# A change to a kernel

A Trainium2 kernel in raw Bass. Each change is traced through the code before it is run; then its result is given, and at the end why.

## The inputs

The reference program's inputs, by name, type and shape:

~~~text
x: float32 [8, 256, 1024]
ctx_4096: float32 [8, 256, 1024]
L0_xattn_Wq: float32 [1024, 1024]
L0_xattn_bq: float32 [1024]
L0_xattn_Wk: float32 [1024, 1024]
L0_xattn_bk: float32 [1024]
L0_ffn_gate_q: int32 [3584, 1024]
L0_ffn_gate_absmax: float32 [57344]
L0_ffn_up_q: int32 [3584, 1024]
L0_ffn_up_absmax: float32 [57344]
L0_ffn_down_q: int32 [1024, 3584]
L0_ffn_down_absmax: float32 [57344]
~~~

## The kernel

This version passes the check below. Parts that the changes do not touch are left out, as marked.

~~~python
from contextlib import ExitStack
import numpy as np
import concourse.bass as bass
from concourse import mybir
ALU = mybir.AluOpType
ACT = mybir.ActivationFunctionType
AX = mybir.AxisListType
F32 = mybir.dt.float32
F16 = mybir.dt.float16
BF16 = mybir.dt.bfloat16
I32 = mybir.dt.int32
P = 128
BANK = 512
BATCH, SEQ, DIM = 8, 256, 1024
HID = 3584
QBLOCK = 64
TOK = BATCH * SEQ
KT = DIM // P
NT = TOK // P
TB = SEQ // P
CH = HID // P
KB = DIM // QBLOCK
MB = HID // QBLOCK
EPS = 1e-5
SCORE_SCALE = float(DIM) ** -0.5
X_SCALE = 1024.0
W_SCALE = 1024.0
# ... lines 28 to 32 left out
P_SCALE = 1024.0
TINY = 1e-15
RSQRT_SEED = 0x5F3759DF
# ... lines 36 to 51 stand in the diff
EVENTS = 12
PERIODS = CH // 2
FIRST_UNITS = 4
UNITS = 6 * CH
LEAD = 2
NBLK = TOK // BANK
Q_RING, P_RING, T_RING = 3, 3, 2
ROW_BANK, COL_BANK = 4, 3
EARLY_UNITS = 3
def unit_of(p, e):
    u = FIRST_UNITS + EVENTS * p + e
    if e < 4:
        return u, 2 * p + 1, (e // 2, e % 2)
    if e < 6:
        return u, 2 * p, (2, e - 4)
    if e < 10:
        return u, 2 * p + 2, ((e - 6) // 2, e % 2)
    return u, 2 * p + 1, (2, e - 10)
# ... lines 70 to 77 left out
def wait(eng, sem, count):
    if not isinstance(count, int) or count > 0:
        eng.wait_ge(sem, count)
PARTS = ((0, 0), (0, 1), (1, 0))
def rsqrt(nc, out, var, guess, tmp, link):
# ... lines 83 to 85 left out
    for _ in range(NEWTON_STEPS):
# ... lines 87 to 90 left out
    yield link(nc.vector.tensor_scalar(out, out, X_SCALE, None, ALU.mult))
class Shared:
    pass
class Units:
    def __init__(self, nc, stack):
        def sb(name, shape, dt):
            return stack.enter_context(nc.sbuf_tensor(name, shape, dt))
# ... lines 98 to 110 stand in the diff
        self.s_wlo = sem("s_wlo")
def load_unit(nc, eng, un, t, u, ring, chunk, kind):
    mat, half = kind
    if mat < 2:
        src = (t.gate_q, t.up_q)[mat][bass.ds(chunk * P, P), half * BANK:(half + 1) * BANK]
        eng.dma_start(un.q[:, ring, :], src).then_inc(un.s_q[ring], 16)
    else:
# ... lines 118 to 158 stand in the diff
    dve.wait_ge(un.s_whi, u + 1)
    nc.vector.scalar_tensor_tensor(out=un.halves[:, ring, 1, :], in0=un.w[:, slot, :], scalar=1.0, in1=un.halves[:, ring, 0, :],
                                   op0=ALU.mult, op1=ALU.subtract).then_inc(un.s_wlo, 1)
def turn_unit(nc, sp, un, u, ring, dst):
    sp.wait_ge(un.s_wlo, u + 1)
    sp.dma_start(dst.rearrange("p a k m -> p (a k) m"), un.halves[:, ring, :, :].rearrange("p a c -> p (a c)"),
                 transpose=True).then_inc(un.s_turned[ring], 16)
def turned_count(u):
    return 16 * (u // T_RING + 1)
def xattn_ffn_kernel(nc, x, ctx, Wq, bq, Wk, bk, gate_q, gate_absmax, up_q, up_absmax, down_q, down_absmax, out):
    with ExitStack() as whole:
        def sb(name, shape, dt):
            return whole.enter_context(nc.sbuf_tensor(name, shape, dt))
# ... lines 172 to 174 left out
        t.gate_absmax, t.up_absmax, t.down_absmax = gate_absmax, up_absmax, down_absmax
# ... lines 176 to 178 left out
        t.y = sb("y", [P, NT, DIM], F32)
        t.xT = sb("xT", [P, NBLK, 2, KT, BANK], F16)
        t.ident = sb("ident", [P, P], F32)
        t.sg = sb("sg", [P, CH, KB], F32)
        t.su = sb("su", [P, CH, KB], F32)
        t.sd = sb("sd", [P, KT, MB], F32)
        t.gate_out = sb("gate_out", [P, CH], F32)
        t.up_out = sb("up_out", [P, CH], F32)
        t.y_out = sb("y_out", [P, 1], F32)
        t.mv = sb("mv", [P, NT, 2], F32)
        t.rstd = sb("rstd", [P, NT], F32)
# ... lines 190 to 192 left out
        t.ps = whole.enter_context(nc.psum_tensor("ps", [P, 8, BANK], F32))
        un = Units(nc, whole)
# ... lines 195 to 212 left out
def prepare(nc, t, un):
    with ExitStack() as st:
        def sb(name, shape, dt):
            return st.enter_context(nc.sbuf_tensor(name, shape, dt))
        def sem(name):
            return st.enter_context(nc.semaphore(name))
        ps, y = t.ps, t.y
        HALVES = DIM // BANK
# ... lines 221 to 225 left out
        wq = t.xT[:, 0:2].rearrange("p n a k t -> p (n a k t)").bitcast(F32).rearrange("p (k d) -> p k d", k=KT)
# ... lines 227 to 235 left out
        w_in = sb("w_in", [P, 2], F32)
        Sg = sb("Sg", [P, CH], F32)
        Su = sb("Su", [P, CH], F32)
        Rs = sb("Rs", [P, CH], F32)
        wmax = sb("wmax", [P, 3, KT], F32)
        top = sb("top", [P, 5], F32)
        topall = sb("topall", [P, 5], F32)
# ... lines 243 to 249 stand in the diff
            return place.bitcast(F16).rearrange("p (a d) -> p a d", a=2)
        s_split_hi, s_split_lo, s_xsum, s_mean, s_xdev = (sem(n) for n in ("s_split_hi", "s_split_lo", "s_xsum", "s_mean", "s_xdev"))
        A_IN_2 = A_BOUND / (DIM * W_BOUND * W_BOUND)
        s_w = [sem(f"s_w{k}") for k in range(KT)]
# ... lines 254 to 260 stand in the diff
        with nc.Block() as block:
            @block.sync
            def _(sp):
                for k in range(KT):
                    rows = slice(k * P, (k + 1) * P)
                    sp.dma_start(wq[:, k, :], t.Wq[rows, :]).then_inc(s_w[k], 16)
                    sp.dma_start(wk[:, k, 0:BANK], t.Wk[rows, 0:BANK]).then_inc(s_w[k], 16)
                for k in range(KT):
                    sp.dma_start(wk[:, k, BANK:DIM], t.Wk[k * P:(k + 1) * P, BANK:DIM]).then_inc(s_wk2[k], 16)
                for n in range(XQ):
                    tiles = slice(n * NT // XQ, (n + 1) * NT // XQ)
                    sp.dma_start(y[:, tiles, :], t.x_t[:, tiles, :]).then_inc(s_x[n], 16)
                sp.dma_start(t.sg[:, :, :], t.gate_absmax.rearrange("(c p b) -> p c b", p=P, b=KB)).then_inc(s_abs, 16)
                sp.dma_start(t.su[:, :, :], t.up_absmax.rearrange("(c p b) -> p c b", p=P, b=KB)).then_inc(s_abs, 16)
                sp.dma_start(t.sd[:, :, :], t.down_absmax.rearrange("(k p b) -> p k b", p=P, b=MB)).then_inc(s_abs, 16)
                sp.wait_ge(s_split_used, 3)
                sp.dma_start(t.keys[:, :, :], t.ctx_t[0]).then_inc(s_keys, 16)
            @block.scalar
            def _(act):
                act.dma_start(bqk[:, 0, :], t.bq.rearrange("(k p) -> p k", p=P),
                              allow_slow_non_contiguous=True).then_inc(s_b, 16)
                act.dma_start(bqk[:, 1, :], t.bk.rearrange("(k p) -> p k", p=P),
                              allow_slow_non_contiguous=True).then_inc(s_b, 16)
                for n, chunk, kind in first:
                    load_unit(nc, act, un, t, n, n % Q_RING, chunk, kind)
                def x_sum(i):
                    if i % (NT // XQ) == 0:
                        act.wait_ge(s_x[i * XQ // NT], 16)
                    wait(act, s_xsum, i)
# ... lines 290 to 294 left out
                def hi_parts(h, scale):
                    for n, i in enumerate(BANKS):
                        act.wait_ge(s_acc, h * KT + n + 1)
                        nc.scalar.activation(t.A[:, 0, i, h * BANK:(h + 1) * BANK], ps[:, i, :], ACT.Copy,
                                             scale=scale).then_inc(s_ahi, 1)
# ... lines 300 to 302 left out
                for k in range(KT):
                    wait(act, s_split_lo, k)
                    wait(act, s_rows, k)
                    nc.scalar.activation(wq16(k)[:, 0, :], wq[:, k, :], ACT.Copy, scale=w_in[:, 0:1])
                    nc.scalar.activation(wk16(k)[:, 0, :], wk[:, k, BANK:DIM], ACT.Copy, scale=w_in[:, 1:2]).then_inc(s_split_hi, 1)
# ... lines 308 to 314 left out
                            x_square(i)
                for i in range(4 * (KT - SPLITS_FIRST), NT):
# ... lines 317 to 323 stand in the diff
                nc.gpsimd.memset(t.ident[:, :], 0.0).then_inc(s_id, 1)
                nc.gpsimd.memset(ones[:, :], 1.0).then_inc(s_id, 1)
                pool.wait_ge(s_id, 2)
                nc.gpsimd.affine_select(out=t.ident[:, :], in_=t.ident[:, :], compare_op=ALU.not_equal, fill=1.0, base=0,
                                        pattern=[[-1, P]], channel_multiplier=1).then_inc(s_id, 1)
                pool.wait_ge(s_top, 1)
# ... lines 330 to 338 stand in the diff
            def _(pe):
                for k in range(KT):
                    pe.wait_ge(s_w[k], 32)
                    for i in BANKS:
                        last = nc.tensor.matmul(ps[:, i, :], wq[:, k, i * P:(i + 1) * P], wk[:, k, 0:BANK], start=k == 0, stop=k == KT - 1)
# ... lines 344 to 360 left out
                pe.wait_ge(s_sums, 1)
# ... lines 362 to 367 left out
            def _(dve):
                done = [0]
                def link(op):
                    done[0] += 1
                    op.then_inc(s_self, 1)
                    dve.wait_ge(s_self, done[0])
# ... lines 374 to 379 left out
                def bias_sums(k):
                    for j, wt in enumerate((wq, wk)):
# ... lines 382 to 384 left out
                        else:
                            link(nc.vector.scalar_tensor_tensor(out=sums[:, j, :], in0=wt[:, k, :], scalar=b, in1=sums[:, j, :],
                                                                op0=ALU.mult, op1=ALU.add))
                def unit_scales():
                    dve.wait_ge(s_abs, 48)
                    for n, (S, s) in enumerate(((Sg, t.sg), (Su, t.su))):
                        link(nc.vector.tensor_reduce(S[:, :], s[:, :, :], axis=AX.X, op=ALU.max, apply_absolute_value=True))
                        link(nc.vector.tensor_scalar(S[:, :], S[:, :], TINY, None, ALU.max))
                        link(nc.vector.reciprocal(Rs[:, :], S[:, :]))
# ... lines 394 to 401 stand in the diff
                    nc.vector.tensor_scalar(top[:, 1:2], top[:, 1:2], TINY, None, ALU.max).then_inc(s_top, 1)
                def down_scales():
                    dve.wait_ge(s_topall, 2)
                    link(nc.vector.reciprocal(rtop[:, 0:2], topall[:, 0:2]))
                    nc.vector.tensor_scalar(t.up_out[:, :], Su[:, :], rtop[:, 0:1], H_BOUND_SCALE / (X_SCALE * W_SCALE),
                                            ALU.mult, ALU.mult)
                    nc.vector.tensor_scalar(t.sd[:, :, :], t.sd[:, :, :], rtop[:, 1:2], W_SCALE, ALU.mult, ALU.mult)
                    link(nc.vector.tensor_scalar(t.y_out[:, :], topall[:, 0:1], topall[:, 1:2], None, ALU.mult))
                    nc.vector.tensor_scalar(t.y_out[:, :], t.y_out[:, :], 1.0 / (H_BOUND_SCALE * W_SCALE), None, ALU.mult)
                for k in range(KT):
                    dve.wait_ge(s_w[k], 32)
                    nc.vector.tensor_reduce(wmax[:, 0, k:k + 1], wq[:, k, :], axis=AX.X, op=ALU.max, apply_absolute_value=True)
                    nc.vector.tensor_reduce(wmax[:, 1, k:k + 1], wk[:, k, 0:BANK], axis=AX.X, op=ALU.max, apply_absolute_value=True)
                for k in range(KT):
                    dve.wait_ge(s_wk2[k], 16)
                    last = nc.vector.tensor_reduce(wmax[:, 2, k:k + 1], wk[:, k, BANK:DIM], axis=AX.X, op=ALU.max,
                                                   apply_absolute_value=True)
# ... lines 419 to 421 left out
                dve.wait_ge(s_b, 32)
                nc.vector.tensor_reduce(top[:, 4:5], bqk[:, 0, :], axis=AX.X, op=ALU.max, apply_absolute_value=True)
                nc.vector.tensor_scalar(top[:, 2:4], top[:, 2:4], TINY, None, ALU.max).then_inc(s_top, 1)
# ... lines 425 to 435 left out
                for k in range(KT):
# ... lines 437 to 445 left out
                    if k == SPLITS_FIRST:
                        dve.wait_ge(s_xsum, NT)
                        nc.vector.tensor_scalar(t.mv[:, :, 0], xsum[:, :], 1.0 / DIM, None, ALU.mult)
# ... lines 449 to 456 stand in the diff
                dve.wait_ge(s_keys, 16)
                nc.vector.tensor_reduce(t.kmax[:, :], t.keys[:, :, :], axis=AX.XY, op=ALU.max,
                                        apply_absolute_value=True).then_inc(s_kmax, 1)
                dve.wait_ge(s_xdev, NT)
                link(nc.vector.tensor_scalar(t.mv[:, :, 1], xdev[:, :], 1.0 / DIM, None, ALU.mult))
                for _ in rsqrt(nc, t.rstd[:, :], t.mv[:, :, 1], t.guess[:, :], t.var[:, :], link):
# ... lines 463 to 467 left out
def attend(nc, t, un):
    with ExitStack() as st:
        def sb(name, shape, dt):
            return st.enter_context(nc.sbuf_tensor(name, shape, dt))
        def sem(name):
            return st.enter_context(nc.semaphore(name + "_a"))
# ... lines 474 to 490 left out
        mx, row, top, neg = (sb(n, [P, TB], F32) for n in ("mx", "row", "top_s", "neg"))
        stats = sb("stats2", [P, TB, 2, 6], F32)
        s_keys = sem("s_keys")
        s_kmax, s_kall, s_kin, s_khi, s_klo, s_ktlo, s_rlo, s_ptlo, s_out = (
            sem(n) for n in ("s_kmax", "s_kall", "s_kin", "s_khi", "s_klo", "s_ktlo", "s_rlo", "s_ptlo", "s_attout"))
        s_xn, s_dot, s_t, s_xhi, s_xlo, s_kev, s_r, s_rev, s_scores, s_neg, s_probs = (
            sem(n) for n in ("s_xn", "s_dot", "s_t", "s_xhi", "s_xlo", "s_kev", "s_r", "s_rev", "s_scores", "s_neg", "s_probs"))
        s_pt, s_ptev, s_att, s_y, s_bn, s_stats, s_ln, s_bias, s_self = (
            sem(n) for n in ("s_pt", "s_ptev", "s_att", "s_y", "s_bn", "s_stats", "s_ln", "s_bias", "s_self"))
        HALVES = DIM // BANK
        XG = TB * HALVES
# ... lines 502 to 509 left out
        def unit_dest(u):
            return un.wgu[:, 0, u // 2, u % 2]
# ... lines 512 to 518 stand in the diff
            if isinstance(b, int) and b == BATCH:
                return yn[:, i % 2, cols], [t.xT[:, 0, part, 4 * h:4 * h + 4, i * P:(i + 1) * P] for part in range(2)]
            return xn[:, i, cols], [xnT[:, part, 4 * h:4 * h + 4, i * P:(i + 1) * P] for part in range(2)]
        def batches(eng_loop, step):
            step(0, 0)
            with eng_loop(0, (BATCH - 2) // 2) as j:
# ... lines 525 to 527 left out
        with nc.Block() as block:
            @block.sync
            def _(sp):
                def load(b, parity):
                    sp.wait_ge(s_ktlo, XG * b)
                    sp.dma_start(keys[:, :, :], t.ctx_t[bass.ds(b, 1)].rearrange("o p t d -> p (o t) d")).then_inc(s_keys, 16)
                for u, chunk, kind in later[:Q_RING]:
                    load_unit(nc, sp, un, t, u, u % Q_RING, chunk, kind)
                for u in range(EARLY_UNITS):
                    turn_unit(nc, sp, un, u, u % T_RING, unit_dest(u))
                with nc.sync.Fori(0, (BATCH - 2) // 2) as j:
                    load(2 * j + 1, 1)
                    load(2 * j + 2, 0)
                for u, chunk, kind in later[Q_RING:]:
                    sp.wait_ge(un.s_act, OPS * (u - Q_RING + 1))
                    load_unit(nc, sp, un, t, u, u % Q_RING, chunk, kind)
                load(BATCH - 1, 1)
                turn_unit(nc, sp, un, EARLY_UNITS, EARLY_UNITS % T_RING, unit_dest(EARLY_UNITS))
            @block.gpsimd
            def _(pool):
                def reduce_max(b):
                    pool.wait_ge(s_kmax, b)
                    nc.gpsimd.tensor_tensor(spare[:, :], kmax[:, :], kmax[:, :], ALU.subtract)
                    nc.gpsimd.partition_all_reduce(kall[:, :], kmax[:, :], P, bass.bass_isa.ReduceOp.max).then_inc(s_kall, 1)
                def step(b, parity):
                    first = isinstance(b, int) and b == 0
                    for o in range(KT):
                        pool.wait_ge(s_rev, KT * b + o + 1)
                        nc.gpsimd.tensor_tensor(RT[:, 1, o, :], R32[:, o % R_RING, :], RT[:, 0, o, :], ALU.subtract).then_inc(s_rlo, 1)
                        if o in SCALE_AT[1::2]:
                            i = (o - SCALE_AT[0]) // 2
# ... lines 559 to 569 stand in the diff
            @block.tensor
            def _(pe):
# ... lines 572 to 582 left out
                def finish(b, parity):
                    pe.wait_ge(s_ptlo, b + 1)
                    pe.wait_ge(s_klo, TB * (b + 1))
                    for i in range(TB):
                        for h in range(HALVES):
# ... lines 588 to 590 left out
                            todo = [(k, a, c) for k in range(TB) for a, c in PARTS]
# ... lines 592 to 601 left out
                def turn_x(b, g):
                    if not isinstance(b, int) or b > 0:
                        pe.wait_ge(s_xn, TB * (b - 1) + g // HALVES + 1)
                    if g >= 2:
                        pe.wait_ge(s_xlo, XG * b + g - 1)
                    elif not isinstance(b, int) or b > 0:
                        pe.wait_ge(s_ktlo, XG * b + g - 1)
                    turn(g % 2, x_group(b, g)[0])
                def turn_keys(b, g):
                    if g % HALVES == 0:
                        pe.wait_ge(s_khi, TB * b + g // HALVES + 1)
                    if g < 2:
                        pe.wait_ge(s_xlo, XG * b + XG + g - 1)
                    else:
                        pe.wait_ge(s_ktlo, XG * b + g - 1)
                    turn(g % 2, keys[:, g // HALVES, g % HALVES * BANK:(g % HALVES + 1) * BANK])
                def step(b, parity):
                    first = isinstance(b, int) and b == 0
# ... lines 620 to 659 left out
            def _(act):
                def x_hi(b, g):
                    act.wait_ge(s_t, 2 * XG * b + g + 1)
                    if isinstance(b, int) and b == BATCH and g == 0:
                        act.wait_ge(s_klo, TB * BATCH)
                    nc.scalar.copy(x_group(b, g)[1][0], ps[:, g % 2, :].rearrange("p (k t) -> p k t", k=4)).then_inc(s_xhi, 1)
                def step(b, parity):
                    first = isinstance(b, int) and b == 0
                    last_one = isinstance(b, int) and b == BATCH - 1
                    for o in range(KT):
                        act.wait_ge(s_r, KT * b + o + 1)
                        wait(act, s_rlo, KT * b + o - R_RING + 1)
                        nc.scalar.activation(R32[:, o % R_RING, :], ps[:, 2 + o % 2, 0:SEQ], ACT.Identity, scale=t.a_out[:, 0:1],
                                             bias=t.query_col[:, o:o + 1])
                        nc.scalar.activation(RT[:, 0, o, :], ps[:, 2 + o % 2, 0:SEQ], ACT.Identity, scale=t.a_out[:, 0:1],
                                             bias=t.query_col[:, o:o + 1]).then_inc(s_rev, 1)
                        if o in SCALE_AT:
# ... lines 677 to 680 left out
                            else:
                                nc.scalar.activation(keys[:, i, :], keys[:, i, :], ACT.Copy, scale=k_in[:, 0:1]).then_inc(s_khi, 1)
                        if o == PROBS_AT and not first:
                            turned_probs(b - 1)
                        if o == PROBS_AT and first:
                            for u in range(2, EARLY_UNITS):
                                split_hi(nc, act, un, u, u % P_RING, u % T_RING, turned_count(u))
                        if o in KEYS_AT:
                            g = o - KEYS_AT[0]
                            i, h = g // HALVES, g % HALVES
                            act.wait_ge(s_t, 2 * XG * b + XG + g + 1)
# ... lines 692 to 700 stand in the diff
                    for g in range(len(X_FINISH)):
                        x_hi(b + 1, g)
                    for i in range(TB):
                        x_hi(b + 1, len(X_FINISH) + i)
                        act.wait_ge(s_neg, TB * b + i + 1)
                        nc.scalar.activation(probs[:, i, :], ps[:, 4 + i, 0:SEQ], ACT.Exp, bias=neg[:, i:i + 1],
                                             scale=exp_out[:, parity:parity + 1], accum_out=sums[:, i:i + 1]).then_inc(s_probs, 1)
                def turned_probs(b):
                    act.wait_ge(s_pt, b + 1)
                    nc.scalar.activation(probsT[:, 0, :, :].rearrange("p k t -> p (k t)"), ps[:, 4, :], ACT.Copy,
                                         scale=P_SCALE).then_inc(s_ptev, 1)
# ... lines 712 to 722 left out
            def _(dve):
                LINKS = 6 * TB + 2
                seen = [0]
                def link(b, op):
                    seen[0] += 1
                    op.then_inc(s_self, 1)
                    dve.wait_ge(s_self, LINKS * b + seen[0])
# ... lines 730 to 734 left out
                def normalise(b):
                    for i in range(TB):
                        dve.wait_ge(s_t, 2 * XG * (b - 1) + HALVES * (i + 1))
# ... lines 738 to 742 left out
                def bias_dots(b, parity):
                    for i in range(TB):
                        if not isinstance(b, int) or b > 0:
                            dve.wait_ge(s_xn, TB * (b - 1) + i + 1)
                        wait(dve, s_dot, TB * b + i)
# ... lines 748 to 760 left out
                def key_max(b):
                    dve.wait_ge(s_keys, 16 * b)
                    nc.vector.tensor_reduce(kmax[:, :], keys[:, :, :], axis=AX.XY, op=ALU.max,
                                            apply_absolute_value=True).then_inc(s_kmax, 1)
# ... lines 765 to 806 left out
                def residual(b, parity):
                    for i in range(TB):
                        for h in range(HALVES):
# ... lines 810 to 812 left out
                            nc.vector.scalar_tensor_tensor(out=tile, in0=ps[:, 6 + n % 2, :], scalar=rsum[:, parity, i:i + 1],
                                                           in1=tile, op0=ALU.mult, op1=ALU.add).then_inc(s_y, 1)
                            if n in X_FINISH:
                                x_lo(b + 2, X_FINISH.index(n))
                def scales_of_most():
                    dve.wait_ge(s_stats, BATCH - 2)
# ... lines 819 to 824 left out
                def statistics(b):
# ... lines 826 to 831 left out
                    nc.vector.tensor_copy(t.all_stats[:, bass.ds(TB * b, TB), :, :], stats[:, :, :, :]).then_inc(s_stats, 1)
                def step(b, parity):
                    first = isinstance(b, int) and b == 0
# ... lines 835 to 841 left out
                    if last_one:
                        split_lo(nc, dve, un, EARLY_UNITS, EARLY_UNITS % P_RING, EARLY_UNITS % T_RING)
                        scales_of_most()
                        normalise_y(0)
                        normalise_y(1)
                    elif not first:
# ... lines 848 to 854 stand in the diff
                                pass
                        keys_lo(b, g)
                        if first and g == 0:
                            dve.wait_ge(s_bias, 1)
                            bias_dots(0, 0)
                        if first and g == 1:
# ... lines 861 to 895 left out
                for n in range(ATT):
                    i, h = n // HALVES, n % HALVES
                    cols = slice(h * BANK, (h + 1) * BANK)
                    dve.wait_ge(s_att, ATT * (BATCH - 1) + n + 1)
# ... lines 900 to 905 left out
def feed_forward(nc, t, un):
    with ExitStack() as st:
        def sb(name, shape, dt):
            return st.enter_context(nc.sbuf_tensor(name, shape, dt))
        def sem(name):
            return st.enter_context(nc.semaphore(name + "_f"))
# ... lines 912 to 919 left out
        s_xn, s_xt, s_xhi, s_xlo, s_g, s_u, s_silu, s_h, s_hhi, s_hlo, s_down, s_y, s_out, s_gate, s_self = (
            sem(n) for n in names)
        HALVES = DIM // BANK
# ... lines 923 to 926 left out
        XG = HALVES * NT // NBLK
        def weights_of(chunk_odd, down_parity, kind):
            mat, half = kind
# ... lines 930 to 940 left out
        def ahead(p, e, lead=LEAD):
            return (p, e + lead) if e + lead < EVENTS else (p + 1, e + lead - EVENTS)
        def exists(p, e):
            if isinstance(p, int) and p >= PERIODS:
                return False
            return has_unit(p, e)
        def count(p, e):
            u = FIRST_UNITS + EVENTS * p + e
            return u - 4 if isinstance(p, int) and p == PERIODS - 1 and e >= 10 else u
        def periods(eng_loop, period):
            period(0, 0)
            with eng_loop(0, (PERIODS - 2) // 2) as j:
                period(2 * j + 1, 1)
                period(2 * j + 2, 0)
# ... lines 955 to 960 stand in the diff
            return t.xT[:, n, part, 4 * half:4 * half + 4, i * P:(i + 1) * P]
        def next_x(p, e):
            return range((e + 1) * XG, (e + 2) * XG) if isinstance(p, int) and p == 0 and e < NBLK - 1 else ()
        with nc.Block() as block:
            @block.sync
            def _(sp):
                def load(u, ring, pair, chunk, kind):
                    if kind != (2, 0):
                        sp.wait_ge(un.s_act, OPS * (u + pair - Q_RING + 1))
                    load_unit(nc, sp, un, t, u, ring, chunk, kind)
                def load_of(p, e):
                    _, chunk, kind = unit_of(p, e)
                    u = count(p, e)
                    if not exists(p, e - 1) and kind == (2, 0):
                        sp.wait_ge(un.s_act, OPS * (u - Q_RING + 1))
                    load(u, slot_number(u, e) % Q_RING, e in (3, 9), chunk, kind)
                def turn(p, parity, e):
                    first = isinstance(p, int) and p == 0
                    if e == 0 and not first:
                        sp.wait_ge(s_u, NBLK * 2 * p)
                    if e == 6:
                        sp.wait_ge(s_u, NBLK * (2 * p + 1))
                    if e == 10 and not first:
                        sp.wait_ge(s_down, OUT * p)
# ... lines 985 to 997 left out
                for tiles in STORES:
                    sp.wait_ge(s_y, OUT * (PERIODS - 1) + (start + tiles) * HALVES)
                    sp.dma_start(t.out_t[:, start:start + tiles, :], y[:, start:start + tiles, :]).then_inc(s_out, 16)
                    start += tiles
# ... lines 1002 to 1012 stand in the diff
                    pool.wait_ge(s_hhi, b + 1)
                    cols = slice(n * BANK, (n + 1) * BANK)
                    s = slot_of(odd, parity)
# ... lines 1016 to 1038 stand in the diff
                    if not isinstance(u, int):
                        t_count = t_count + 16 * (EVENTS // T_RING) * p
                    split_hi(nc, act, un, u, k % P_RING, k % T_RING, t_count)
                def silu(p, e):
# ... lines 1043 to 1045 left out
                    wait(act, s_hlo, b - 1)
                    if e == 0:
                        act.wait_ge(s_gate, p + 1)
                    nc.scalar.activation(act_buf[:, n % 2, :], ps[:, 2 + n % 2, :], ACT.Silu,
                                         scale=gate_now[:, odd:odd + 1]).then_inc(s_silu, 1)
                def hidden_hi(p, parity, e):
                    odd, n = block_of(p, e)
                    act.wait_ge(s_h, NBLK * (2 * p + odd) + n + 1)
                    nc.scalar.copy(h[:, slot_of(odd, parity), 0, n * BANK:(n + 1) * BANK], act_buf[:, n % 2, :]).then_inc(s_hhi, 1)
# ... lines 1055 to 1076 stand in the diff
                def norm(i):
                    wait(dve, s_xt, HALVES * (i - 1) - XG)
                    nc.vector.tensor_scalar(xn[:, i % 2, :], y[:, i, :], t.mv[:, i, 0:1], t.rstd[:, i:i + 1],
                                            ALU.subtract, ALU.mult).then_inc(s_xn, 1)
                def x_lo(n):
                    dve.wait_ge(s_xhi, n - XG + 1)
# ... lines 1083 to 1095 left out
                def add_down(p, n):
# ... lines 1097 to 1099 left out
                    nc.vector.scalar_tensor_tensor(out=y[:, i, cols], in0=ps[:, 6 + n % 2, :], scalar=t.y_out[:, 0:1],
                                                   in1=y[:, i, cols], op0=ALU.mult, op1=ALU.add).then_inc(s_y, 1)
                def period(p, parity):
                    wait(dve, s_silu, 2 * NBLK * p)
                    nc.vector.tensor_copy(gate_now[:, :], t.gate_out[:, bass.ds(2 * p, 2)]).then_inc(s_gate, 1)
                    for e in range(EVENTS):
                        if exists(p, e):
                            weights_lo(p, e)
                        p2, e2 = ahead(p, e)
# ... lines 1109 to 1115 stand in the diff
                                    for _ in late:
                                        pass
                                norm(n // HALVES + 1)
                            x_lo(n)
                            next(todo, None)
                            for _, _ in zip(range(LATE_STEPS), late):
                                pass
                        if down_of(p, e) is not None:
                            for n in range(OUT // 4):
                                add_down(p - 1, down_of(p, e) * OUT // 4 + n)
                                next(todo, None)
                        for _ in todo:
# ... lines 1128 to 1131 left out
                def link(op):
                    seen[0] += 1
                    op.then_inc(s_self, 1)
                    dve.wait_ge(s_self, seen[0])
# ... lines 1136 to 1152 left out
            def _(pe):
# ... lines 1154 to 1159 left out
                def turn_x(n):
                    pe.wait_ge(s_xn, (n - XG) // HALVES + 1)
                    wait(pe, s_xlo, n - XG - 1)
# ... lines 1163 to 1166 left out
                def gate_up(p, e):
# ... lines 1168 to 1170 left out
                    groups = iter(next_x(p, e))
# ... lines 1172 to 1182 left out
                def down(p, parity, n):
# ... lines 1184 to 1186 left out
                    todo = [(s, a, c) for s in (slot_of(0, parity), slot_of(1, parity)) for a, c in PARTS]
# ... lines 1188 to 1222 left out
def kernel(**inputs):
# ... lines 1224 to 1226 left out
    arrays, args = {}, []
    for name in _INS:
        a = np.ascontiguousarray(inputs[name])
        arrays[f"in_{name}"] = a
        args.append(nc.dram_tensor(f"in_{name}", a.shape, mybir.dt.from_np(a.dtype), kind="ExternalInput").ap())
    args.append(nc.dram_tensor("out_0", (BATCH, SEQ, DIM), F32, kind="ExternalOutput").ap())
# ... lines 1233 to 1235 left out
~~~

## The check

Each version is built for the chip and then run in the instruction-level simulator with its race detector on. The run must end, and the outputs must be finite and agree with the reference within bounds. A version can fail by a data race, a semaphore race, a deadlock, NaN or inf, wrong values, a read of memory that it has not written, or a refusal by the build. The simulator fills memory that was never written with NaN and refuses most reads of bytes that still belong to an earlier tile.

## Change 1, to the kernel above

~~~diff
--- before.py
+++ after.py
@@ -36,16 +36,18 @@
 NEWTON_STEPS = 3
 ZERO_CODE = 7.0
 FACTORS = [
-    (0.16843146085739136, -2.5078866481781006, 0.005980083718895912),
-    (0.16843146085739136, -1.8140839338302612, 0.1702844202518463),
-    (0.16843146085739136, -2.2222657203674316, 0.07722912728786469),
-    (0.16843144595623016, -0.31645941734313965, 0.07142763584852219),
-    (0.16843146085739136, -0.7382349967956543, 0.15366360545158386),
-    (0.16843147575855255, -1.310221791267395, 0.17072737216949463),
-    (0.16843146085739136, -0.024128910154104233, 0.005195258650928736),
+    ([(0.13333334028720856, -0.6359373331069946), (1.0, -1.8498919010162354)], -3.845786255654402),
+    ([(0.13333334028720856, -0.42463418841362), (1.0, -1.6254229545593262)], 0.47254418803059156),
+    ([(0.13333332538604736, -0.8548705577850342), (1.0, -0.7889454364776611), (1.0, -0.2129720002412796)], 0.16474547817920235),
+    ([(0.13333334028720856, -1.0502116680145264), (1.0, -1.040198802947998), (0.7122480869293213, -0.3756430447101593)],
+     -0.29121193344383817),
 ]
+SQUARES = [(0, 0), (1, 0), (0, 1), (1, 1), (2, 0), (3, 0), (2, 1), (3, 1), (2, 2), (3, 2)]
+READY = [max(n for n, (f, _) in enumerate(SQUARES) if f == i) + 1 for i in range(len(FACTORS))]
 NF = len(FACTORS)
-OPS = NF + 1
+OPS = len(SQUARES)
+STEPS = NF + 1
+SQ_RING = 4
 GU_EVENT = {0: (0, 0), 1: (0, 1), 2: (0, 2), 3: (0, 3), 8: (1, 0), 9: (1, 1), 10: (1, 2), 11: (1, 3)}
 FIRST_GU_EVENT = {0: (0, 0), 1: (0, 1), 2: (0, 2), 3: (0, 3), 4: (1, 0), 6: (1, 1), 8: (1, 2), 10: (1, 3)}
 DOWN_EVENT = {4: 0, 5: 1, 6: 2, 7: 3}
@@ -98,13 +100,12 @@
         def sem(name):
             return stack.enter_context(nc.semaphore(name))
         self.q = sb("q", [P, Q_RING, BANK], I32)
-        self.sq = sb("sq", [P, 2, BANK], F32)
+        self.sq = sb("sq", [P, SQ_RING, BANK], F32)
         self.w = sb("w", [P, P_RING, BANK], F32)
         self.halves = sb("halves", [P, T_RING, 2, BANK], F16)
         self.wgu = sb("wgu", [P, 2, 2, 2, 2, 4, P], F16)
         self.s_q = [sem(f"s_q{i}") for i in range(Q_RING)]
         self.s_act = sem("s_act")
-        self.s_scaled = sem("s_scaled")
         self.s_fac = sem("s_fac")
         self.s_turned = [sem(f"s_turned{i}") for i in range(T_RING)]
         self.s_whi = sem("s_whi")
@@ -118,41 +119,42 @@
         src = t.down_q.rearrange("(k p) (c m) -> p k c m", p=P, m=P)[:, 4 * half:4 * half + 4, bass.ds(chunk, 1), :]
         src = src.rearrange("p k o m -> p k (o m)")
         eng.dma_start(un.q[:, ring, :].rearrange("p (k m) -> p k m", k=4), src).then_inc(un.s_q[ring], 16)
-def scale_unit(nc, pool, un, t, u, slot, chunk, kind):
+def look_up(nc, act, un, u, ring, q_count, ops):
+    for i in ops:
+        f, level = SQUARES[i]
+        a, b = FACTORS[f][0][level]
+        place = un.sq[:, f % SQ_RING, :]
+        if i == 0:
+            act.wait_ge(un.s_q[ring], q_count)
+        if level == 0:
+            wait(act, un.s_fac, STEPS * (u - 1) + f + 2)
+            nc.scalar.activation(place, un.q[:, ring, :], ACT.Square, bias=b, scale=a).then_inc(un.s_act, 1)
+        else:
+            act.wait_ge(un.s_act, OPS * u + SQUARES.index((f, level - 1)) + 1)
+            nc.scalar.activation(place, place, ACT.Square, bias=b, scale=a).then_inc(un.s_act, 1)
+def factors(nc, dve, un, t, u, slot, ring, q_count, chunk, kind):
     mat, half = kind
-    pool.wait_ge(un.s_act, OPS * u + 1)
     if mat < 2:
-        tile = un.w[:, slot, :].rearrange("p (b j) -> p b j", j=QBLOCK)
+        shape = dict(rearrange_str="p (b j) -> p b j", j=QBLOCK)
         s = (t.sg, t.su)[mat][:, bass.ds(chunk, 1), half * KB // 2:(half + 1) * KB // 2]
         s = s.rearrange("p o b -> p (o b)").rearrange("p (b j) -> p b j", j=1).broadcast_to([P, KB // 2, QBLOCK])
     else:
-        tile = un.w[:, slot, :].rearrange("p (k b j) -> p k b j", k=4, j=QBLOCK)
+        shape = dict(rearrange_str="p (k b j) -> p k b j", k=4, j=QBLOCK)
         s = t.sd[:, 4 * half:4 * half + 4, bass.ds(chunk * 2, 2)]
         s = s.rearrange("p k (b j) -> p k b j", j=1).broadcast_to([P, 4, 2, QBLOCK])
-    nc.gpsimd.tensor_tensor(tile, tile, s, ALU.mult).then_inc(un.s_scaled, 1)
-def look_up(nc, act, un, u, slot, ring, q_count, even, ops):
-    for i in ops:
-        if i == 0:
-            act.wait_ge(un.s_q[ring], q_count)
-            wait(act, un.s_wlo, u - P_RING + 1)
-            nc.scalar.activation(un.w[:, slot, :], un.q[:, ring, :], ACT.Copy, bias=-ZERO_CODE).then_inc(un.s_act, 1)
-        else:
-            wait(act, un.s_fac, NF * u + i - 2)
-            a, b, _ = FACTORS[i - 1]
-            nc.scalar.activation(un.sq[:, (i - even) % 2, :], un.q[:, ring, :], ACT.Square, bias=b,
-                                 scale=a).then_inc(un.s_act, 1)
-def factors(nc, dve, un, u, slot, even):
+    dve.wait_ge(un.s_q[ring], q_count)
+    wait(dve, un.s_wlo, u - P_RING + 1)
+    nc.vector.scalar_tensor_tensor(out=un.w[:, slot, :].rearrange(**shape), in0=un.q[:, ring, :].rearrange(**shape), scalar=-ZERO_CODE,
+                                   in1=s, op0=ALU.add, op1=ALU.mult).then_inc(un.s_fac, 1)
+    yield
     for i in range(NF):
-        if i == 0:
-            dve.wait_ge(un.s_scaled, u + 1)
-        else:
-            dve.wait_ge(un.s_fac, NF * u + i)
-        dve.wait_ge(un.s_act, OPS * u + i + 2)
-        nc.vector.scalar_tensor_tensor(out=un.w[:, slot, :], in0=un.sq[:, (i + 1 - even) % 2, :], scalar=FACTORS[i][2],
+        dve.wait_ge(un.s_fac, STEPS * u + i + 1)
+        dve.wait_ge(un.s_act, OPS * u + READY[i])
+        nc.vector.scalar_tensor_tensor(out=un.w[:, slot, :], in0=un.sq[:, i % SQ_RING, :], scalar=FACTORS[i][1],
                                        in1=un.w[:, slot, :], op0=ALU.add, op1=ALU.mult).then_inc(un.s_fac, 1)
         yield
 def split_hi(nc, act, un, u, slot, ring, t_count):
-    act.wait_ge(un.s_fac, NF * (u + 1))
+    act.wait_ge(un.s_fac, STEPS * (u + 1))
     wait(act, un.s_turned[ring], t_count - 16)
     nc.scalar.copy(un.halves[:, ring, 0, :], un.w[:, slot, :]).then_inc(un.s_whi, 1)
 def split_lo(nc, dve, un, u, slot, ring):
@@ -243,7 +245,7 @@
         rtop = sb("rtop", [P, 4], F32)
         sums = un.wgu[:, 1, :, :, :, :, :].rearrange("p m h a k c -> p (m h a k c)").bitcast(F32).rearrange("p (m d) -> p m d", m=2)
         def wq16(k):
-            place = un.sq[:, :, :].rearrange("p a b -> p (a b)") if k == 0 else wq[:, k - 1, :]
+            place = un.sq[:, 0:2, :].rearrange("p a b -> p (a b)") if k == 0 else wq[:, k - 1, :]
             return place.bitcast(F16).rearrange("p (a d) -> p a d", a=2)
         def wk16(k):
             place = un.w[:, P_RING - 1, :] if k == 0 else wk[:, k - 1, BANK:DIM]
@@ -254,7 +256,7 @@
         s_wk2 = [sem(f"s_wk2{k}") for k in range(KT)]
         s_x = [sem(f"s_x{k}") for k in range(XQ)]
         s_split_used, s_keys, s_kmax, s_rows = (sem(n) for n in ("s_split_used", "s_keys", "s_kmax", "s_rows"))
-        s_b, s_abs, s_id, s_scales, s_sums = (sem(n) for n in ("s_b", "s_abs", "s_id", "s_scales", "s_sums"))
+        s_b, s_abs, s_id, s_sums = (sem(n) for n in ("s_b", "s_abs", "s_id", "s_sums"))
         s_acc, s_ahi, s_alo, s_top, s_topall, s_ain, s_self = (
             sem(n) for n in ("s_acc", "s_ahi", "s_alo", "s_top", "s_topall", "s_ain", "s_self"))
         first = [(n, 0, (n // 2, n % 2)) for n in range(EARLY_UNITS)]
@@ -317,7 +319,7 @@
                     x_square(i)
                 act.wait_ge(s_split_used, 1)
                 for n, chunk, kind in first:
-                    look_up(nc, act, un, n, n % P_RING, n % Q_RING, 16 * (n // Q_RING + 1), n % 2 == 0, range(OPS))
+                    look_up(nc, act, un, n, n % Q_RING, 16 * (n // Q_RING + 1), range(OPS))
                 hi_parts(1, A_IN_2)
             @block.gpsimd
             def _(pool):
@@ -330,9 +332,6 @@
                 nc.gpsimd.partition_all_reduce(topall[:, 2:5], top[:, 2:5], P, bass.bass_isa.ReduceOp.max).then_inc(s_topall, 1)
                 pool.wait_ge(s_top, 2)
                 nc.gpsimd.partition_all_reduce(topall[:, 0:2], top[:, 0:2], P, bass.bass_isa.ReduceOp.max).then_inc(s_topall, 1)
-                pool.wait_ge(s_scales, 1)
-                for n, chunk, kind in first:
-                    scale_unit(nc, pool, un, t, n, n % P_RING, chunk, kind)
                 pool.wait_ge(s_kmax, 1)
                 nc.gpsimd.partition_all_reduce(t.kall[:, :], t.kmax[:, :], P, bass.bass_isa.ReduceOp.max)
             @block.tensor
@@ -394,8 +393,7 @@
                         link(nc.vector.tensor_scalar(Rs[:, :], Rs[:, :], W_SCALE, None, ALU.mult))
                         link(nc.vector.tensor_tensor(s[:, :, :], s[:, :, :],
                                                      Rs[:, :].rearrange("p (c o) -> p c o", o=1).broadcast_to([P, CH, KB]), ALU.mult))
-                    nc.vector.tensor_scalar(t.gate_out[:, :], Sg[:, :], 1.0 / (X_SCALE * W_SCALE), None,
-                                            ALU.mult).then_inc(s_scales, 1)
+                    nc.vector.tensor_scalar(t.gate_out[:, :], Sg[:, :], 1.0 / (X_SCALE * W_SCALE), None, ALU.mult)
                     link(nc.vector.tensor_tensor(Rs[:, :], Sg[:, :], Su[:, :], ALU.mult))
                     link(nc.vector.tensor_reduce(top[:, 0:1], Rs[:, :], axis=AX.X, op=ALU.max))
                     link(nc.vector.tensor_reduce(top[:, 1:2], t.sd[:, :, :], axis=AX.XY, op=ALU.max, apply_absolute_value=True))
@@ -449,8 +447,8 @@
                         nc.vector.tensor_scalar(minus_mean[:, :], xsum[:, :], -1.0 / DIM, None, ALU.mult).then_inc(s_mean, 1)
                 unit_scales()
                 down_scales()
-                for n, _, _ in first:
-                    for _ in factors(nc, dve, un, n, n % P_RING, n % 2 == 0):
+                for n, chunk, kind in first:
+                    for _ in factors(nc, dve, un, t, n, n % P_RING, n % Q_RING, 16 * (n // Q_RING + 1), chunk, kind):
                         pass
                 link(nc.vector.tensor_tensor(prod[:, :], bqk[:, 0, :], bqk[:, 1, :], ALU.mult))
                 nc.vector.reduce_sum(bsum[:, :], prod[:, :], axis=AX.X).then_inc(s_sums, 1)
@@ -512,7 +510,7 @@
         later = [unit_of(0, n - FIRST_UNITS) if n >= FIRST_UNITS else (n, 0, (n // 2, n % 2))
                  for n in range(EARLY_UNITS, FIRST_UNITS + LEAD)]
         LATER = {0: later[:2], BATCH - 1: later[2:]}
-        FACTORS_AT = {0: (NF, 1, 2, 2), BATCH - 1: (3, 1, 1, 1)}
+        FACTORS_AT = {0: (STEPS, 1, 2, 2), BATCH - 1: (3, 1, 1, 1)}
         def x_group(b, g):
             i, h = g // HALVES, g % HALVES
             cols = slice(h * BANK, (h + 1) * BANK)
@@ -559,11 +557,6 @@
                             pool.wait_ge(s_khi, TB * b + i + 1)
                             nc.gpsimd.tensor_tensor(keys16[:, parity, 1, i, :], keys[:, i, :], keys16[:, parity, 0, i, :],
                                                     ALU.subtract).then_inc(s_klo, 1)
-                        units = LATER.get(b, ()) if isinstance(b, int) else ()
-                        for n in range(o * len(units), (o + 1) * len(units)):
-                            if n % OPS == 0:
-                                u, chunk, kind = units[n // OPS]
-                                scale_unit(nc, pool, un, t, u, u % P_RING, chunk, kind)
                     if not (isinstance(b, int) and b == BATCH - 1):
                         reduce_max(b + 1)
                 batches(nc.gpsimd.Fori, step)
@@ -692,9 +685,9 @@
                             nc.scalar.copy(keysT[:, 0, 4 * h:4 * h + 4, i * P:(i + 1) * P],
                                            ps[:, g % 2, :].rearrange("p (k t) -> p k t", k=4)).then_inc(s_kev, 1)
                         units = LATER.get(b, ()) if isinstance(b, int) else ()
-                        for n in range(o * len(units), (o + 1) * len(units)):
+                        for n in range(o * OPS * len(units) // KT, (o + 1) * OPS * len(units) // KT):
                             u = units[n // OPS][0]
-                            look_up(nc, act, un, u, u % P_RING, u % Q_RING, 16 * (u // Q_RING + 1), u % 2 == 0, (n % OPS,))
+                            look_up(nc, act, un, u, u % Q_RING, 16 * (u // Q_RING + 1), (n % OPS,))
                         if last_one and o == 0:
                             split_hi(nc, act, un, EARLY_UNITS, EARLY_UNITS % P_RING, EARLY_UNITS % T_RING,
                                      turned_count(EARLY_UNITS))
@@ -848,7 +841,8 @@
                         normalise(b + 1)
                         bias_dots(b + 1, 1 - parity)
                     units = LATER.get(b, ()) if isinstance(b, int) else ()
-                    todo = (0 for u, _, _ in units for _ in factors(nc, dve, un, u, u % P_RING, u % 2 == 0))
+                    todo = (0 for u, chunk, kind in units
+                            for _ in factors(nc, dve, un, t, u, u % P_RING, u % Q_RING, 16 * (u // Q_RING + 1), chunk, kind))
                     for g in range(XG):
                         if units:
                             for _, _ in zip(range(FACTORS_AT[b][g]), todo):
@@ -955,6 +949,13 @@
             period(PERIODS - 1, (PERIODS - 1) % 2)
         def slot_number(u, e):
             return u if isinstance(u, int) else FIRST_UNITS + e
+        def loaded(p, e):
+            u = count(p, e)
+            k = slot_number(u, e)
+            q_count = 16 * (k // Q_RING + 1)
+            if not isinstance(u, int):
+                q_count = q_count + 16 * (EVENTS // Q_RING) * p
+            return k % Q_RING, q_count
         def x_part(n, part):
             i, half = n // HALVES, n % HALVES
             i, n = i % (BANK // P), i // (BANK // P)
@@ -1002,11 +1003,6 @@
                 sp.wait_ge(s_out, 16 * len(STORES))
             @block.gpsimd
             def _(pool):
-                def scale(p, e):
-                    if exists(p, e):
-                        _, chunk, kind = unit_of(p, e)
-                        u = count(p, e)
-                        scale_unit(nc, pool, un, t, u, slot_number(u, e) % P_RING, chunk, kind)
                 def hidden_lo(p, parity, e):
                     odd, n = block_of(p, e)
                     b = NBLK * (2 * p + odd) + n
@@ -1016,23 +1012,14 @@
                     nc.gpsimd.tensor_tensor(h[:, s, 1, cols], act_buf[:, n % 2, :], h[:, s, 0, cols], ALU.subtract).then_inc(s_hlo, 1)
                 def period(p, parity):
                     for e in range(EVENTS):
-                        scale(*ahead(p, e, LEAD + 1))
                         if block_of(p, e):
                             hidden_lo(p, parity, e)
-                scale(0, LEAD)
                 periods(nc.gpsimd.Fori, period)
             @block.scalar
             def _(act):
                 def x_hi(n):
                     act.wait_ge(s_xt, n - XG + 1)
                     nc.scalar.copy(x_part(n, 0), ps[:, 6 + n % 2, :].rearrange("p (k t) -> p k t", k=4)).then_inc(s_xhi, 1)
-                def unit_args(p, e):
-                    u = count(p, e)
-                    k = slot_number(u, e)
-                    q_count = 16 * (k // Q_RING + 1)
-                    if not isinstance(u, int):
-                        q_count = q_count + 16 * (EVENTS // Q_RING) * p
-                    return u, k % P_RING, k % Q_RING, q_count, e % 2 == 0
                 def weights_hi(p, e):
                     u, k = count(p, e), slot_number(count(p, e), e)
                     t_count = turned_count(k)
@@ -1055,22 +1042,19 @@
                 def period(p, parity):
                     for e in range(EVENTS):
                         p2, e2 = ahead(p, e)
-                        args = unit_args(p2, e2) if exists(p2, e2) else None
+                        args = (count(p2, e2), *loaded(p2, e2)) if exists(p2, e2) else None
                         groups = next_x(p, e)
                         if exists(p, e):
                             weights_hi(p, e)
                         for i in range(OPS):
                             if i == OPS // 2 and block_of(p, e):
                                 silu(p, e)
-                            if args and i > 0:
+                            if args:
                                 look_up(nc, act, un, *args, (i,))
-                            if groups:
+                            if i < len(groups):
                                 x_hi(groups[i])
-                        if exists(*ahead(p, e, LEAD + 1)):
-                            look_up(nc, act, un, *unit_args(*ahead(p, e, LEAD + 1)), (0,))
                         if block_of(p, e):
                             hidden_hi(p, parity, e)
-                look_up(nc, act, un, *unit_args(0, LEAD), (0,))
                 periods(nc.scalar.Fori, period)
             @block.vector
             def _(dve):
@@ -1109,7 +1093,7 @@
                         todo = iter(())
                         if exists(p2, e2):
                             u = count(p2, e2)
-                            todo = factors(nc, dve, un, u, slot_number(u, e2) % P_RING, e2 % 2 == 0)
+                            todo = factors(nc, dve, un, t, u, slot_number(u, e2) % P_RING, *loaded(p2, e2), *unit_of(p2, e2)[1:])
                         for n in next_x(p, e):
                             if n % HALVES == 0 and n // HALVES + 1 < NT:
                                 if n // HALVES + 1 == NT - 2 * TB:
~~~

### Trace

1. Hunks in order.
- Constants: 4 factors with nested squares. `SQUARES` has 10 entries, so `OPS` = 10, `STEPS` = 5, `SQ_RING` = 4.
- `Units`: `sq` grows by two 2 KiB slots; `s_scaled` goes.
- `scale_unit` (GpSimd) goes. `look_up` only squares into `sq`. `factors` first reads `un.q` and a scale into `un.w`, then applies four steps. `split_hi` counts `STEPS`.
- `prepare`: `wq16(0)` uses `sq` slots 0 and 1; `s_scales` goes; calls change.
- `attend`: `FACTORS_AT`, the spread of lookups over `o`, and the calls change; the GpSimd scaling goes.
- `feed_forward`: `loaded` is new; the GpSimd scaling and the advance lookup of op 0 go; ACT runs ops 0 to 9, with `x_hi(groups[i])` after op i when `i < len(groups)`; the DVE `todo` call changes.

2. Lookup counts. `SQUARES` positions: f0 at 0, 2; f1 at 1, 3; f2 at 4, 6, 8; f3 at 5, 7, 9. So `READY` = [3, 4, 9, 10]. DVE factor i waits `OPS * u + READY[i]`, which is the last square of f = i. A level-0 square waits `STEPS * (u - 1) + f + 2`: for u = 1, f = 0 that is 2, meaning step 0 and factor 0 of unit 0 have finished, so slot 0 is free. For f = 3 it is 5, all of unit 0. Higher levels wait on `s_act` for the level below, as an in-place rewrite on ACT needs. The `sq` ring is ordered.

3. `prepare`. Does DVE overwrite `un.w` slot 2 while it still holds `wk16(0)`? Slot 2 is first written by step 0 of unit 2, which has no direct wait on `s_split_used`. DVE has by then passed unit 0's `dve.wait_ge(un.s_act, OPS * u + READY[i])`, and ACT issues those lookups after `act.wait_ge(s_split_used, 1)`. The order is inherited. The scales `sg` and `su` used by units 0 to 2 are written under `link(...)`, so the DVE read-after-write that the Trainium skill (VectorE: DVE Perf Modes) warns about is waited for. These places close.

4. Operands. Step 0 has int32 `un.q` as in0, fp32 scale as in1 and fp32 out, all in SBUF from partition 0. The down form has three free dims with a broadcast on the last. The Trainium skill says the engine computes in fp32 and converts integer inputs; codes of this size are exact. Whether the builder takes this down-weight view on this instruction is not shown by a printed line, and the finding does not rest on it.

5. `attend`. `later` is units 3, 4, 5. At b = 0, `FACTORS_AT` is (5, 1, 2, 2) = 10 = two units of 5 steps. ACT does ops of unit 3 at o = 0 to 3 (2 + 3 + 2 + 3) and of unit 4 afterwards. Unit 4, f = 0 waits `s_fac` 17 and f = 3 waits 20, all from unit 3's steps, which DVE runs at g = 0. Unit 3's steps need `s_act` 39 and 40, met by o = 3. No wait there points at a later op of unit 4. The new DVE wait on `s_wlo` is 1 for unit 3, 2 for unit 4 and 3 for unit 5; formerly ACT held those counts before op 0 and DVE waited on ACT at the same positions, so the split order required is unchanged. The budget at b = 7 is 6, above 5.

6. `un.q` reuse. DVE now reads `un.q` in step 0, while `load` waits only `un.s_act`. Does ACT finishing unit u imply DVE step 0 of unit u? The f = 3 wait reaches only `STEPS * u`, which is unit u - 1. So `s_act` at OPS * (u + 1) does not in general order DVE's read against the DMA for u + 3, except where the pair term asks one unit more. An earlier `turn_unit` wait on `s_wlo` could cover it, but the SP sequence is left out. This stays a possible race. The first load that could meet it is unit 12, waiting `s_act` >= 100.

7. `feed_forward`, p = 0, e = 0. NT = 16, NBLK = 4, HALVES = 2, so XG = 8 and `next_x(0, 0)` is n = 8 to 15. `ahead(0, 0)` is (0, 2), unit 6. ACT runs, for each i, `look_up(..., (i,))` and then `x_hi(groups[i])`. Therefore op 8 of unit 6 is issued after x_hi of n = 8 to 15.
DVE runs, for each n: a norm when n is even, `x_lo(n)`, `next(todo, None)`.
- n = 8: norm(5), x_lo(8), step 0 (no ACT square needed).
- n = 9: x_lo(9), factor 0 needs 3 squares (op 2).
- n = 10: norm(6), x_lo(10), factor 1 needs 4 squares (op 3).
- n = 11: x_lo(11), factor 2 needs `READY[2]` = 9 squares, that is op 8.
Is op 8 reachable while DVE stands there?

8. ACT must pass x_hi(14), which waits `s_xt` >= 14 - 8 + 1 = 7. PE's `turn_x(14)` waits `s_xn` >= (14 - 8) // 2 + 1 = 4 and `s_xlo` >= 14 - 8 - 1 = 5. DVE has issued x_lo for 8, 9, 10, 11 only, so four low parts. The fifth is x_lo(12), behind the blocked factor 2. The norm supply agrees: norm(4) must precede n = 8, norm(5) and norm(6) ran, and norm(7) comes at n = 12, also behind the block. Increments inside `x_lo` are on left-out lines, but `dve.wait_ge(un.s_act, ...)` stops DVE before x_lo(12) whatever they are, and the count of 5 matches bank `6 + n % 2` being free for n = 14 after x_lo(12).
The cycle is: DVE factor 2 waits for ACT op 8; ACT op 8 follows x_hi(14); x_hi(14) waits for PE turn 14; turn 14 waits for DVE x_lo(12), behind factor 2.

9. Could something loosen it? ACT, DVE and PE each follow the printed issue order, and a semaphore wait holds its own stream. Squares 0 to 6 of unit 6 can finish, giving `s_act` 67, against the 69 that DVE needs. The old code had `factors` wait for count i + 2, op i + 1, which follows x_hi of relative group i only. So old factor 3 at n = 11 needed op 4, after x_hi(11), and the old interleave was free. The new factor 2 skips ahead to op 8 because f2 has three levels interleaved with f3's. The `late` generator runs after `next(todo, None)` and cannot help.

10. The race of step 6 is not reached first: unit 12's load needs `s_act` 100, and ACT stops at 67. Other removed waits (`s_scaled`, `s_scales`) went together with their GpSimd work, and `hidden_lo` keeps its own.

11. Ranking: the four-link cycle in event 0 of the feed-forward holds on every schedule. The `un.q` reuse hazard is only possible and lies after it. The three-free-dim operand is a small build risk. The forecast is a hang in the first feed-forward event.

Verdict before the run: it deadlocks (chance of passing: 4 in 100).

### Result

The version was refused by the build.

~~~text
AssertionError: scalar_tensor_tensor: in1 lowers to [[448, 128], [56, 4], [1, 2], [0, 64]], which has 3 free dimensions of more than one element; the compiler back end takes at most two besides the partition dimension (contiguous dimensions merge: slice or rearrange the operand so that they do, or issue one scalar_tensor_tensor per outer index) (the compiler back end: "ScalarTensorTensor instruction requires 2D or 3D inputs")
  line 1133, in _: periods(nc.vector.Fori, period)
  line 945, in periods: period(0, 0)
  line 1104, in period: next(todo, None)
  line 147, in factors: nc.vector.scalar_tensor_tensor(out=un.w[:, slot, :].rearrange(**shape), in0=un.q[:, ring, :].rearrange(**shape), scalar=-ZERO_CODE,
~~~

## Trying a fix

Lowered in1 is `t.sd` for a down unit: [56, 4] over k, [1, 2] over b, [0, 64] repeating each scale. None merge, so three free dimensions exceed two. Event 2 of period 0 asks for unit 10, kind (2, 0). The new `factors` put this operand on `scalar_tensor_tensor`; gate and up have two. One instruction per b leaves [56, 4], [0, 64], two instructions instead of four. Behind the refusal lie steps 6 and 8's faults, plus one in `attend`: at b = 7, g = 1, factor 2 needs op 8, issued at o = 7, after key turn 3, which needs `keys_lo(b, 1)`. Factors must come later there and among the x groups, and `load_unit` must await the DVE's reader. The old budgets, 12 of 14 and 6 of 7, imply a left-out drain.

~~~diff
--- before.py
+++ after.py
@@ -112,4 +112,5 @@
         self.s_wlo = sem("s_wlo")
 def load_unit(nc, eng, un, t, u, ring, chunk, kind):
+    wait(eng, un.s_fac, STEPS * (u - Q_RING) + 1)
     mat, half = kind
     if mat < 2:
@@ -141,10 +142,12 @@
     else:
         shape = dict(rearrange_str="p (k b j) -> p k b j", k=4, j=QBLOCK)
-        s = t.sd[:, 4 * half:4 * half + 4, bass.ds(chunk * 2, 2)]
-        s = s.rearrange("p k (b j) -> p k b j", j=1).broadcast_to([P, 4, 2, QBLOCK])
+        s = [t.sd[:, 4 * half:4 * half + 4, bass.ds(chunk * 2 + b, 1)].broadcast_to([P, 4, QBLOCK]) for b in range(2)]
     dve.wait_ge(un.s_q[ring], q_count)
     wait(dve, un.s_wlo, u - P_RING + 1)
-    nc.vector.scalar_tensor_tensor(out=un.w[:, slot, :].rearrange(**shape), in0=un.q[:, ring, :].rearrange(**shape), scalar=-ZERO_CODE,
-                                   in1=s, op0=ALU.add, op1=ALU.mult).then_inc(un.s_fac, 1)
+    tile, codes = un.w[:, slot, :].rearrange(**shape), un.q[:, ring, :].rearrange(**shape)
+    pieces = [(tile, codes, s)] if mat < 2 else [(tile[:, :, b, :], codes[:, :, b, :], s[b]) for b in range(2)]
+    for dst, src, scale in pieces:
+        last = nc.vector.scalar_tensor_tensor(out=dst, in0=src, scalar=-ZERO_CODE, in1=scale, op0=ALU.add, op1=ALU.mult)
+    last.then_inc(un.s_fac, 1)
     yield
     for i in range(NF):
@@ -511,5 +514,5 @@
                  for n in range(EARLY_UNITS, FIRST_UNITS + LEAD)]
         LATER = {0: later[:2], BATCH - 1: later[2:]}
-        FACTORS_AT = {0: (STEPS, 1, 2, 2), BATCH - 1: (3, 1, 1, 1)}
+        FACTORS_AT = {0: (STEPS, 1, 2, 0), BATCH - 1: (3, 0, 0, 0)}
         def x_group(b, g):
             i, h = g // HALVES, g % HALVES
@@ -1102,5 +1105,6 @@
                                 norm(n // HALVES + 1)
                             x_lo(n)
-                            next(todo, None)
+                            if n % XG not in (3, 4):
+                                next(todo, None)
                             for _, _ in zip(range(LATE_STEPS), late):
                                 pass
~~~

Each down piece has two free dimensions, and the last one's increment keeps `STEPS` at 5. Factor 2 now follows the sixth x_lo of an event, which is what x_hi of the eighth group needs before op 8. The load waits for step 0 of unit u - 3. Main risks: the deferred steps rest on a likely drain in left-out lines of `attend`, and step 0 of unit 0 in `prepare` no longer waits for ACT, which matters if its `w` slot serves as scratch. Chance of passing: 66 in 100.

The patched version passed the check.

The pass confirms two-dimensional pieces and that `attend` issues the deferred steps, which the try inferred from left-out lines; the patched version was not run on a chip. It cures the fault. `FACTORS_AT` at b = 0 defers two steps with no need shown. The cause's "unit 10" is false: event 2 looks ahead to e = 4, and `FIRST_UNITS + EVENTS * p + e` with p = 0 and e = 4 gives unit 8. No run tested the added waits or budgets alone.

## Why change 1 failed

The deciding rule comes from the message: `scalar_tensor_tensor` takes at most two free dimensions of more than one element besides the partition, after contiguous ones merge. Before the change `scale_unit` gave the same view of `t.sd` to `nc.gpsimd.tensor_tensor`, a different instruction, and that built. The full `out` and `in0` views are contiguous and merge; the broadcast scales do not.

On a chip. The build refuses this version, so no program exists and nothing reaches a chip.

The trace in hindsight. Step 4 had the operand: "three free dims with a broadcast on the last". It left legality open as unprinted, and step 11 called it "a small build risk", though a refusal precedes any hang. The move from GpSimd `tensor_tensor` to `scalar_tensor_tensor` stood in the diff; the limit itself is in the message only.

The cycle of steps 7 to 9 recounts correctly but was not run. The patched version lacks it: `if n % XG not in (3, 4)` puts factor 2 after x_lo(13), and x_hi of the last group before op 8 needs no later low part than that.

The race of step 6 was not run either; the `un.s_fac` wait in `load_unit` orders each load after the DVE's read.

Step 5 closed too early: it checked the budget at batch 7, not the position of each factor. With `(3, 1, 1, 1)` a hang is likely there, also not run; `(3, 0, 0, 0)` avoids it. It would come before the feed-forward, so step 11 likely placed the hang too late.

To carry over. When work moves to another instruction, such as GpSimd `tensor_tensor` to `scalar_tensor_tensor`, write out each operand's steps and counts, merge the contiguous dimensions, and count the free ones left for every kind of unit, before tracing semaphores.
